# Time-mix phase: the clipping of the exponent arguments moves from the Vector engine to the Scalar engine, with new waits around `arg`, `fac`, `xx` and `dd`

A Trainium2 kernel in raw Bass, reviewed for correctness before it was run.

## The reference

~~~python
import numpy as np
import jax
import jax.numpy as jnp
def _softmax(x, axis=-1):
    return jax.nn.softmax(x, axis=axis)
def _gelu(x):
    return jax.nn.gelu(x, approximate=True)
def _silu(x):
    return jax.nn.silu(x)
def _sigmoid(x):
    return jax.nn.sigmoid(x)
def _layernorm(x, axis=-1, eps=1e-05):
    m = jnp.mean(x, axis=axis, keepdims=True)
    v = jnp.var(x, axis=axis, keepdims=True)
    return (x - m) / jnp.sqrt(v + eps)
def _scatter_add(tgt, idx, src, axis=0):
    return tgt.at[idx].add(src)
def _segment_sum(src, seg, n):
    return jax.ops.segment_sum(src, seg, n)
kernel_name = 'mk_sandwich_d2_jaxref_r8_994ced'
def setup_inputs(seed: int=0):
    np.random.seed(seed)
    _w = jnp.asarray
    def _L0_attn_setup():
        import jax, jax.numpy as jnp
        import numpy as np
        from jax import lax
        D_MODEL = 128
        B, T = (4, 256)
        LN_EPS = 1e-05
        def _ln(x, w, b):
            mu = jnp.mean(x, axis=-1, keepdims=True)
            var = jnp.mean((x - mu) ** 2, axis=-1, keepdims=True)
            return (x - mu) * lax.rsqrt(var + LN_EPS) * w + b
        def _wkv(u, k, v):
            Bb, Tt, C = k.shape
            def step(carry, kv):
                aa, bb = carry
                kk, vv = kv
                p = jnp.maximum(bb, u + kk)
                e1 = jnp.exp(bb - p)
                e2 = jnp.exp(u + kk - p)
                out = (e1 * aa + e2 * vv) / (e1 + e2)
                p2 = jnp.maximum(bb, kk)
                e1b = jnp.exp(bb - p2)
                e2b = jnp.exp(kk - p2)
                return ((e1b * aa + e2b * vv, p2 + jnp.log(e1b + e2b)), out)
            init = (jnp.zeros((Bb, C), k.dtype), jnp.zeros((Bb, C), k.dtype))
            _, outs = lax.scan(step, init, (jnp.swapaxes(k, 0, 1), jnp.swapaxes(v, 0, 1)))
            return jnp.swapaxes(outs, 0, 1)
        key = jax.random.key(seed)
        ks = jax.random.split(key, 12)
        C = D_MODEL
        s = 0.02
        return {'x': jax.random.normal(ks[0], (B, T, C), jnp.float32), 'time_decay': jax.random.normal(ks[1], (C,), jnp.float32), 'time_first': jax.random.normal(ks[2], (C,), jnp.float32) * 0.5, 'time_shift': jax.random.normal(ks[3], (1, 1, C), jnp.float32) * 0.1, 'Wk': jax.random.normal(ks[4], (C, C), jnp.float32) * s, 'Wv': jax.random.normal(ks[5], (C, C), jnp.float32) * s, 'Wr': jax.random.normal(ks[6], (C, C), jnp.float32) * s, 'Wck': jax.random.normal(ks[7], (4 * C, C), jnp.float32) * s, 'Wcv': jax.random.normal(ks[8], (C, 4 * C), jnp.float32) * s, 'Wcr': jax.random.normal(ks[9], (C, C), jnp.float32) * s, 'ln1_w': jnp.ones((C,), jnp.float32), 'ln1_b': jnp.zeros((C,), jnp.float32), 'ln2_w': jnp.ones((C,), jnp.float32), 'ln2_b': jnp.zeros((C,), jnp.float32)}
    _L0_attn_in = _L0_attn_setup()
    def _L0_ffn_setup():
        import jax, jax.numpy as jnp
        import numpy as np
        D_IN, D_HID = (128, 512)
        def _ternary(key, shape):
            return jax.random.randint(key, shape, -1, 2).astype(jnp.float32)
        def _tlin(x, w, s):
            return jnp.einsum('bsi,oi->bso', x, w) * s
        key = jax.random.key(seed)
        ks = jax.random.split(key, 12)
        inv = lambda fan: 1.0 / np.sqrt(fan).astype(np.float32)
        return {'x': jax.random.normal(ks[0], (4, 256, D_IN), dtype=jnp.float32), 'w1_w': _ternary(ks[1], (D_HID, D_IN)), 'w1_s': jax.random.uniform(ks[2], (D_HID,), dtype=jnp.float32) * inv(D_IN), 'w2_w': _ternary(ks[3], (D_HID, D_IN)), 'w2_s': jax.random.uniform(ks[4], (D_HID,), dtype=jnp.float32) * inv(D_IN), 'h1_w': _ternary(ks[5], (D_HID, D_HID)), 'h1_s': jax.random.uniform(ks[6], (D_HID,), dtype=jnp.float32) * inv(D_HID), 'h2_w': _ternary(ks[7], (D_HID, D_HID)), 'h2_s': jax.random.uniform(ks[8], (D_HID,), dtype=jnp.float32) * inv(D_HID), 'w3_w': _ternary(ks[9], (D_IN, D_HID)), 'w3_s': jax.random.uniform(ks[10], (D_IN,), dtype=jnp.float32) * inv(D_HID)}
    _L0_ffn_in = _L0_ffn_setup()
    def _L1_attn_setup():
        import jax, jax.numpy as jnp
        import numpy as np
        B, S, H = (1, 256, 128)
        INTER, K, DST, DTR = (256, 4, 16, 64)
        def _ssm(dA, dBu, C):
            xs = (jnp.moveaxis(dA, 1, 0), jnp.moveaxis(dBu, 1, 0), jnp.moveaxis(C, 1, 0))
            state0 = jnp.zeros(dA.shape[:1] + dA.shape[2:], dA.dtype)
            def step(state, inp):
                Ai, dBui, Ci = inp
                state = Ai * state + dBui
                y = jnp.einsum('bhd,bd->bh', state, Ci)
                return (state, y)
            _, ys = jax.lax.scan(step, state0, xs)
            return jnp.moveaxis(ys, 0, 1)
        key = jax.random.key(seed)
        ks = jax.random.split(key, 10)
        sc = 0.02
        return {'x': jax.random.normal(ks[0], (B, S, H), jnp.float32), 'W_in': jax.random.normal(ks[1], (H, 2 * INTER), jnp.float32) * sc, 'conv_w': jax.random.normal(ks[2], (K, 1, INTER), jnp.float32) * sc, 'conv_b': jax.random.normal(ks[3], (INTER,), jnp.float32) * sc, 'W_x': jax.random.normal(ks[4], (INTER, DTR + 2 * DST), jnp.float32) * sc, 'W_dt': jax.random.normal(ks[5], (DTR, INTER), jnp.float32) * sc, 'b_dt': jax.random.normal(ks[6], (INTER,), jnp.float32) * sc, 'A_log': jax.random.normal(ks[7], (INTER, DST), jnp.float32) * sc, 'D': jax.random.normal(ks[8], (INTER,), jnp.float32) * sc, 'W_out': jax.random.normal(ks[9], (INTER, H), jnp.float32) * sc}
    _L1_attn_in = _L1_attn_setup()
    def _L1_ffn_setup():
        import jax, jax.numpy as jnp
        import numpy as np
        HIDDEN = 128
        FFN = 512
        NUM_EXPERTS = 8
        TOP_K = 2
        BATCH, SEQ = (2, 256)
        key = jax.random.key(seed)
        ks = jax.random.split(key, 6)
        s_h = 1.0 / np.sqrt(HIDDEN)
        s_f = 1.0 / np.sqrt(FFN)
        return {'hidden_states': jax.random.normal(ks[0], (BATCH, SEQ, HIDDEN), jnp.float32), 'gate_w': jax.random.uniform(ks[1], (HIDDEN, NUM_EXPERTS), jnp.float32, -s_h, s_h), 'gate_b': jax.random.uniform(ks[2], (NUM_EXPERTS,), jnp.float32, -s_h, s_h), 'w1': jax.random.uniform(ks[3], (NUM_EXPERTS, HIDDEN, FFN), jnp.float32, -s_h, s_h), 'w3': jax.random.uniform(ks[4], (NUM_EXPERTS, HIDDEN, FFN), jnp.float32, -s_h, s_h), 'w2': jax.random.uniform(ks[5], (NUM_EXPERTS, FFN, HIDDEN), jnp.float32, -s_f, s_f)}
    _L1_ffn_in = _L1_ffn_setup()
    _d = {'L0_attn_x': _L0_attn_in['x'], 'L0_attn_time_decay': _L0_attn_in['time_decay'], 'L0_attn_time_first': _L0_attn_in['time_first'], 'L0_attn_time_shift': _L0_attn_in['time_shift'], 'L0_attn_Wk': _L0_attn_in['Wk'], 'L0_attn_Wv': _L0_attn_in['Wv'], 'L0_attn_Wr': _L0_attn_in['Wr'], 'L0_attn_Wck': _L0_attn_in['Wck'], 'L0_attn_Wcv': _L0_attn_in['Wcv'], 'L0_attn_Wcr': _L0_attn_in['Wcr'], 'L0_attn_ln1_w': _L0_attn_in['ln1_w'], 'L0_attn_ln1_b': _L0_attn_in['ln1_b'], 'L0_attn_ln2_w': _L0_attn_in['ln2_w'], 'L0_attn_ln2_b': _L0_attn_in['ln2_b'], 'L0_ffn_w1_w': _L0_ffn_in['w1_w'], 'L0_ffn_w1_s': _L0_ffn_in['w1_s'], 'L0_ffn_w2_w': _L0_ffn_in['w2_w'], 'L0_ffn_w2_s': _L0_ffn_in['w2_s'], 'L0_ffn_h1_w': _L0_ffn_in['h1_w'], 'L0_ffn_h1_s': _L0_ffn_in['h1_s'], 'L0_ffn_h2_w': _L0_ffn_in['h2_w'], 'L0_ffn_h2_s': _L0_ffn_in['h2_s'], 'L0_ffn_w3_w': _L0_ffn_in['w3_w'], 'L0_ffn_w3_s': _L0_ffn_in['w3_s'], 'L1_attn_W_in': _L1_attn_in['W_in'], 'L1_attn_conv_w': _L1_attn_in['conv_w'], 'L1_attn_conv_b': _L1_attn_in['conv_b'], 'L1_attn_W_x': _L1_attn_in['W_x'], 'L1_attn_W_dt': _L1_attn_in['W_dt'], 'L1_attn_b_dt': _L1_attn_in['b_dt'], 'L1_attn_A_log': _L1_attn_in['A_log'], 'L1_attn_D': _L1_attn_in['D'], 'L1_attn_W_out': _L1_attn_in['W_out'], 'L1_ffn_gate_w': _L1_ffn_in['gate_w'], 'L1_ffn_gate_b': _L1_ffn_in['gate_b'], 'L1_ffn_w1': _L1_ffn_in['w1'], 'L1_ffn_w3': _L1_ffn_in['w3'], 'L1_ffn_w2': _L1_ffn_in['w2']}
    _x0 = _d['L0_attn_x']
    _d['L0_attn_x'] = jax.random.normal(jax.random.fold_in(jax.random.key(seed), 1), (2, 2048, 128), dtype=_x0.dtype)
    del _x0
    return _d
def reference(L0_attn_x, L0_attn_time_decay, L0_attn_time_first, L0_attn_time_shift, L0_attn_Wk, L0_attn_Wv, L0_attn_Wr, L0_attn_Wck, L0_attn_Wcv, L0_attn_Wcr, L0_attn_ln1_w, L0_attn_ln1_b, L0_attn_ln2_w, L0_attn_ln2_b, L0_ffn_w1_w, L0_ffn_w1_s, L0_ffn_w2_w, L0_ffn_w2_s, L0_ffn_h1_w, L0_ffn_h1_s, L0_ffn_h2_w, L0_ffn_h2_s, L0_ffn_w3_w, L0_ffn_w3_s, L1_attn_W_in, L1_attn_conv_w, L1_attn_conv_b, L1_attn_W_x, L1_attn_W_dt, L1_attn_b_dt, L1_attn_A_log, L1_attn_D, L1_attn_W_out, L1_ffn_gate_w, L1_ffn_gate_b, L1_ffn_w1, L1_ffn_w3, L1_ffn_w2):
    def _L0_attn_ref(x, time_decay, time_first, time_shift, Wk, Wv, Wr, Wck, Wcv, Wcr, ln1_w, ln1_b, ln2_w, ln2_b):
        import jax, jax.numpy as jnp
        import numpy as np
        from jax import lax
        D_MODEL = 128
        B, T = (4, 256)
        LN_EPS = 1e-05
        def _ln(x, w, b):
            mu = jnp.mean(x, axis=-1, keepdims=True)
            var = jnp.mean((x - mu) ** 2, axis=-1, keepdims=True)
            return (x - mu) * lax.rsqrt(var + LN_EPS) * w + b
        def _wkv(u, k, v):
            Bb, Tt, C = k.shape
            def step(carry, kv):
                aa, bb = carry
                kk, vv = kv
                p = jnp.maximum(bb, u + kk)
                e1 = jnp.exp(bb - p)
                e2 = jnp.exp(u + kk - p)
                out = (e1 * aa + e2 * vv) / (e1 + e2)
                p2 = jnp.maximum(bb, kk)
                e1b = jnp.exp(bb - p2)
                e2b = jnp.exp(kk - p2)
                return ((e1b * aa + e2b * vv, p2 + jnp.log(e1b + e2b)), out)
            init = (jnp.zeros((Bb, C), k.dtype), jnp.zeros((Bb, C), k.dtype))
            _, outs = lax.scan(step, init, (jnp.swapaxes(k, 0, 1), jnp.swapaxes(v, 0, 1)))
            return jnp.swapaxes(outs, 0, 1)
        Bb, Tt, C = x.shape
        ts = time_shift
        h = _ln(x, ln1_w, ln1_b)
        x_shifted = jnp.concatenate([jnp.broadcast_to(ts, (Bb, 1, C)), h[:, :-1, :]], axis=1)
        xxx = h + (h - x_shifted) * ts
        k = jnp.einsum('btc,oc->bto', xxx, Wk)
        v = jnp.einsum('btc,oc->bto', xxx, Wv)
        r = jax.nn.sigmoid(jnp.einsum('btc,oc->bto', xxx, Wr))
        wkv = _wkv(time_first, k, v)
        x = x + r * wkv
        h2 = _ln(x, ln2_w, ln2_b)
        xx2 = jnp.concatenate([h2[:, -1:, :], h2[:, :-1, :]], axis=1)
        xxx2 = h2 + (xx2 - h2) * ts
        kc = jnp.einsum('btc,oc->bto', xxx2, Wck)
        rc = jax.nn.sigmoid(jnp.einsum('btc,oc->bto', xxx2, Wcr))
        vv = jnp.einsum('bth,ch->btc', jax.nn.relu(kc) ** 2, Wcv)
        return x + rc * vv
    def _L0_ffn_ref(x, w1_w, w1_s, w2_w, w2_s, h1_w, h1_s, h2_w, h2_s, w3_w, w3_s):
        import jax, jax.numpy as jnp
        import numpy as np
        D_IN, D_HID = (128, 512)
        def _ternary(key, shape):
            return jax.random.randint(key, shape, -1, 2).astype(jnp.float32)
        def _tlin(x, w, s):
            return jnp.einsum('bsi,oi->bso', x, w) * s
        h = jax.nn.silu(_tlin(x, w1_w, w1_s)) * _tlin(x, w2_w, w2_s)
        h = jax.nn.gelu(_tlin(h, h1_w, h1_s), approximate=False)
        h = jax.nn.gelu(_tlin(h, h2_w, h2_s), approximate=False)
        return _tlin(h, w3_w, w3_s)
    def _L1_attn_ref(x, W_in, conv_w, conv_b, W_x, W_dt, b_dt, A_log, D, W_out):
        import jax, jax.numpy as jnp
        import numpy as np
        B, S, H = (1, 256, 128)
        INTER, K, DST, DTR = (256, 4, 16, 64)
        def _ssm(dA, dBu, C):
            xs = (jnp.moveaxis(dA, 1, 0), jnp.moveaxis(dBu, 1, 0), jnp.moveaxis(C, 1, 0))
            state0 = jnp.zeros(dA.shape[:1] + dA.shape[2:], dA.dtype)
            def step(state, inp):
                Ai, dBui, Ci = inp
                state = Ai * state + dBui
                y = jnp.einsum('bhd,bd->bh', state, Ci)
                return (state, y)
            _, ys = jax.lax.scan(step, state0, xs)
            return jnp.moveaxis(ys, 0, 1)
        proj = x @ W_in
        raw, gate = jnp.split(proj, 2, axis=-1)
        conv = jax.lax.conv_general_dilated(raw, conv_w, window_strides=(1,), padding=[(K - 1, 0)], dimension_numbers=('NWC', 'WIO', 'NWC'), feature_group_count=INTER)
        h = jax.nn.silu(conv + conv_b)
        ssm_p = h @ W_x
        ts, Bmat, C = jnp.split(ssm_p, [DTR, DTR + DST], axis=-1)
        dt = jax.nn.softplus(ts @ W_dt + b_dt)
        A = -jnp.exp(A_log)
        dA = jnp.exp(dt[..., None] * A)
        dBu = dt[..., None] * Bmat[:, :, None, :] * h[..., None]
        y = _ssm(dA, dBu, C)
        y = y + h * D
        y = y * jax.nn.silu(gate)
        return y @ W_out
    def _L1_ffn_ref(hidden_states, gate_w, gate_b, w1, w3, w2):
        import jax, jax.numpy as jnp
        import numpy as np
        HIDDEN = 128
        FFN = 512
        NUM_EXPERTS = 8
        TOP_K = 2
        BATCH, SEQ = (2, 256)
        B, S, D = hidden_states.shape
        T = B * S
        x = hidden_states.reshape(T, D)
        logits = x @ gate_w + gate_b
        probs = jax.nn.softmax(logits.astype(jnp.float32), axis=-1)
        top_w, top_idx = jax.lax.top_k(probs, TOP_K)
        top_w = top_w / jnp.sum(top_w, axis=-1, keepdims=True)
        combine = jnp.zeros((T, NUM_EXPERTS), jnp.float32)
        combine = combine.at[jnp.arange(T)[:, None], top_idx].set(top_w)
        combine = combine.astype(x.dtype)
        h = jax.nn.silu(jnp.einsum('td,edf->tef', x, w1)) * jnp.einsum('td,edf->tef', x, w3)
        out_e = jnp.einsum('tef,efd->ted', h, w2)
        out = jnp.einsum('ted,te->td', out_e, combine)
        return out.reshape(B, S, D)
    x = L0_attn_x
    x = x + _layernorm(_L0_attn_ref(_layernorm(x, axis=-1), L0_attn_time_decay, L0_attn_time_first, L0_attn_time_shift, L0_attn_Wk, L0_attn_Wv, L0_attn_Wr, L0_attn_Wck, L0_attn_Wcv, L0_attn_Wcr, L0_attn_ln1_w, L0_attn_ln1_b, L0_attn_ln2_w, L0_attn_ln2_b), axis=-1)
    x = x + _layernorm(_L0_ffn_ref(_layernorm(x, axis=-1), L0_ffn_w1_w, L0_ffn_w1_s, L0_ffn_w2_w, L0_ffn_w2_s, L0_ffn_h1_w, L0_ffn_h1_s, L0_ffn_h2_w, L0_ffn_h2_s, L0_ffn_w3_w, L0_ffn_w3_s), axis=-1)
    x = x + _layernorm(_L1_attn_ref(_layernorm(x, axis=-1), L1_attn_W_in, L1_attn_conv_w, L1_attn_conv_b, L1_attn_W_x, L1_attn_W_dt, L1_attn_b_dt, L1_attn_A_log, L1_attn_D, L1_attn_W_out), axis=-1)
    x = x + _layernorm(_L1_ffn_ref(_layernorm(x, axis=-1), L1_ffn_gate_w, L1_ffn_gate_b, L1_ffn_w1, L1_ffn_w3, L1_ffn_w2), axis=-1)
    return x
_drawn_inputs = setup_inputs
def setup_inputs(seed=0):
    import zlib
    import numpy as np
    out = dict(_drawn_inputs(seed))
    spreads = {'L0_attn_ln1_w': (1.0, 0.2),
     'L0_attn_ln1_b': (0.0, 0.1),
     'L0_attn_ln2_w': (1.0, 0.6),
     'L0_attn_ln2_b': (0.0, 0.529)}
    factors = {'L0_attn_time_first': 7.533,
     'L0_attn_Wcr': 5.275,
     'L1_attn_W_in': 4.553,
     'L1_attn_conv_w': 6.357,
     'L1_attn_conv_b': 4.697,
     'L1_attn_W_x': 8.0,
     'L1_attn_W_dt': 8.0,
     'L1_attn_b_dt': 8.0,
     'L1_attn_A_log': 8.0,
     'L1_attn_D': 4.685,
     'L1_attn_W_out': 5.554}
    for name, (base, spread) in spreads.items():
        noise = np.random.default_rng([zlib.crc32(name.encode()), seed]).standard_normal(out[name].shape)
        drawn = base * np.exp(spread * noise) if base else spread * noise
        out[name] = jnp.asarray(drawn.astype(out[name].dtype))
    for name, factor in factors.items():
        out[name] = (out[name] * factor).astype(out[name].dtype)
    return out
~~~

## The kernel before

This version passed the check below.

Parts that the change does not touch are left out, as marked.

~~~python
from contextlib import ExitStack, contextmanager
import concourse.bass as bass
from concourse import mybir
F32 = mybir.dt.float32
BF16 = mybir.dt.bfloat16
F16 = mybir.dt.float16
ALU = mybir.AluOpType
ACT = mybir.ActivationFunctionType
AX = mybir.AxisListType
P = 128
B = 2
T = 2048
N = 512
NT = T // N
FFN = 512
FC = FFN // P
INTER = 256
CB = INTER // P
DST = 16
DTR = 64
TAPS = 4
E = 8
EPS = 1e-5
WS = 64.0
PIECES = E + E // 2
VECS = {}
NV = 0
# ... lines 28 to 34 left out
def build(nc, xT, vecs, att_w, cv_w, tern_w, hid_w, w3_w, ssm_w, dt_w, moe_w13, moe_w2, gate_w, consts, selectors, iota_c, outT,
          last_phase=4):
    ctx = ExitStack()
    with ctx:
        def sb(name, shape, dt=F32, scope=ctx):
            return scope.enter_context(nc.sbuf_tensor(name, shape, dt))
        def sem(name):
            return ctx.enter_context(nc.semaphore(name))
        X = sb("X", [P, B, T])
# ... lines 44 to 63 left out
        with ExitStack() as mem12:
            XA = sb("XA", [P, B, T], scope=mem12)
# ... lines 66 to 71 left out
            G = Shared()
# ... lines 73 to 100 left out
def finish(nc, ctx, src, outT):
    done = ctx.enter_context(nc.semaphore("out_done"))
    with nc.Block() as block:
        @block.sync
        def _(sp):
            sp.dma_start(outT, src[:, :, :]).then_inc(done, 16)
            sp.wait_ge(done, 16)
class Shared:
    pass
@contextmanager
def semaphores_of_phase(nc, prefix, names):
    sems = {n: nc.alloc_semaphore(name=prefix + n) for n in names}
# ... lines 113 to 115 left out
def phase_time_mix(nc, G):
    vec, X, XA, G2, col, ds = G.vec, G.X, G.XA, G.G2, G.col, G.ds
    mem = ExitStack()
    with mem:
        def sb(name, shape, dt=F32):
            return mem.enter_context(nc.sbuf_tensor(name, shape, dt))
# ... lines 122 to 127 left out
        run = sb("run1", [P, B, 4, N + 1])
        xx = sb("xx1", [P, B, N])
        arg = sb("arg1", [P, B, 2, N])
        fac = sb("fac1", [P, B, 2, N])
        lns = sb("lns1", [P, B, N])
        dd = sb("dd1", [P, B, N])
        wv = sb("wv1", [P, B, N])
        rs = sb("rs1", [P, 2, B, N])
# ... lines 136 to 138 left out
        C = [mem.enter_context(nc.psum_tensor(f"pC1_{b}", [P, N], F32)) for b in range(B)]
        V = [mem.enter_context(nc.psum_tensor(f"pV1_{b}", [P, N], F32)) for b in range(B)]
        K = [mem.enter_context(nc.psum_tensor(f"pK1_{b}", [P, N], F32)) for b in range(B)]
        R = [mem.enter_context(nc.psum_tensor(f"pR1_{b}", [P, N], F32)) for b in range(B)]
        names = ("carry_init centred squared variance logs rstd xn ln1 tsg mixed keys gates_in values maxima steps argA argB "
                 "factors sums logsum dist argC argD decays vweight gate bv numer diff blend shift gated added "
                 "centred2 squared2 variance2 log2 rstd2 scaled2 carried carried_sums").split()
        S = mem.enter_context(semaphores_of_phase(nc, "tm_", names))
# ... lines 147 to 166 left out
        def _(pe):
# ... lines 168 to 183 left out
            def keys(t):
                for b in range(B):
                    pe.wait_ge(S["mixed"], at(t, b))
                    if t >= 1:
                        pe.wait_ge(S["steps"], at(t - 1, b))
                    nc.tensor.matmul(K[b][:], G.attw[:, 0, :], mix[:, b, :], start=True, stop=True).then_inc(S["keys"], 1)
            def gates(t):
# ... lines 191 to 207 left out
            def ln2_centre(t):
                for b in range(B):
                    pe.wait_ge(S["added"], at(t, b))
                    pe.wait_ge(S["ln1"], at(min(t + 2, NT - 1), b))
                    if t >= NT - 1:
                        pe.wait_ge(S["scaled2"], at(t - 1, b))
# ... lines 214 to 248 left out
        def _(act):
# ... lines 250 to 253 left out
                    act.wait_ge(S["centred"], at(t, b))
                    if t >= 3:
                        act.wait_ge(S["variance2"], at(t - 3, b))
                    nc.scalar.activation(sq[:, b, :], C[b][:], ACT.Square).then_inc(S["squared"], 1)
            def inverse_roots(t):
                for b in range(B):
                    bank = variance_bank(t, b)
                    act.wait_ge(S["variance"], at(t, b))
                    nc.scalar.activation(lnv[:, b, 0:N], bank[:], ACT.Ln, bias=G.eps_c).then_inc(S["logs"], 1)
                    nc.scalar.activation(lnv[:, b, N:2 * N], bank[:], ACT.Ln, bias=G.eps2_c,
                                         scale=1.0 + EPS).then_inc(S["logs"], 1)
                    act.wait_ge(S["logs"], 2 * at(t, b))
                    if t >= 1:
                        act.wait_ge(S["ln1"], at(t - 1, b))
                    if t >= 3:
                        act.wait_ge(S["scaled2"], at(t - 3, b))
                    nc.scalar.activation(rstd[:, b, :], lnv[:, b, :], ACT.Exp, scale=-0.5).then_inc(S["rstd"], 1)
            def ln2_square(t):
                for b in range(B):
                    act.wait_ge(S["centred2"], at(t, b))
                    nc.scalar.activation(sq[:, b, :], C[b][:], ACT.Square).then_inc(S["squared2"], 1)
            def ln2_inverse_root(t):
                for b in range(B):
                    act.wait_ge(S["variance2"], at(t, b))
                    nc.scalar.activation(lnv[:, b, 0:N], R[b][:], ACT.Ln, bias=G.eps_c).then_inc(S["log2"], 1)
                    act.wait_ge(S["log2"], at(t, b))
                    act.wait_ge(S["ln1"], at(min(t + 2, NT - 1), b))
                    if t >= NT - 1:
                        act.wait_ge(S["scaled2"], at(t - 1, b))
                    nc.scalar.activation(rstd[:, b, 0:N], lnv[:, b, 0:N], ACT.Exp, scale=-0.5).then_inc(S["rstd2"], 1)
            def exponentials(t, ready, done):
                for b in range(B):
                    act.wait_ge(ready, at(t, b))
                    nc.scalar.activation(fac[:, b, :, :], arg[:, b, :, :], ACT.Exp).then_inc(done, 1)
            def log_of_sums(t):
                for b in range(B):
                    act.wait_ge(S["sums"], at(t, b))
                    nc.scalar.activation(lns[:, b, :], run[:, b, 2, 0:N], ACT.Ln).then_inc(S["logsum"], 1)
            def value_weights(t):
                for b in range(B):
                    act.wait_ge(S["dist"], at(t, b))
                    if t >= 1:
                        act.wait_ge(S["blend"], at(t - 1, b))
                    nc.scalar.activation(wv[:, b, :], dd[:, b, :], ACT.Sigmoid, scale=-1.0,
                                         bias=col("time_first")).then_inc(S["vweight"], 1)
            def gate(t):
                for b in range(B):
                    act.wait_ge(S["gates_in"], at(t, b))
                    if t >= 2:
                        act.wait_ge(S["gated"], at(t - 2, b))
                    nc.scalar.activation(rs[:, t % 2, b, :], R[b][:], ACT.Sigmoid).then_inc(S["gate"], 1)
            square(0)
            inverse_roots(0)
            square(1)
            inverse_roots(1)
            gate(0)
            act.preload_act_table_set("natural_log_exp_and_others")
            for t in range(NT):
                exponentials(t, S["argB"], S["factors"])
                log_of_sums(t)
                if t >= 1:
                    ln2_square(t - 1)
                exponentials(t, S["argD"], S["decays"])
                if t >= 1:
                    ln2_inverse_root(t - 1)
                value_weights(t)
                if t + 1 < NT:
                    gate(t + 1)
                act.preload_act_table_set("natural_log_exp_and_others")
                if t + 2 < NT:
                    square(t + 2)
                    inverse_roots(t + 2)
            ln2_square(NT - 1)
            ln2_inverse_root(NT - 1)
        @block.gpsimd
        def _(pool):
            for t in range(NT):
                for b in range(B):
                    pool.wait_ge(S["shift"], at(t, b))
                    pool.wait_ge(S["gate"], at(t, b))
                    nc.gpsimd.tensor_tensor(o[:, b, :], o[:, b, :], rs[:, t % 2, b, :], ALU.mult).then_inc(S["gated"], 1)
                    pool.wait_ge(S["gated"], at(t, b))
                    nc.gpsimd.tensor_tensor(XA[:, b, ds(t)], o[:, b, :], xn[:, t % 2, b, :], ALU.add)\
                      .then_inc(S["added"], 1)
        @block.vector
        def _(dve):
            nc.vector.memset(G.eps_c, EPS)
            nc.vector.memset(G.eps2_c, EPS * EPS)
            nc.vector.memset(zeros[:], 0.0)
            dve.wait_ge(G.att_loaded, 48)
            nc.vector.tensor_scalar(G.one_p_ts, col("time_shift"), 1.0, None, ALU.add)
            nc.vector.tensor_scalar(G.one_m_ts, col("time_shift"), -1.0, 1.0, ALU.mult, ALU.add)
            nc.vector.tensor_tensor(G.ts_m_b, col("time_shift"), col("ln1_b"), ALU.subtract).then_inc(S["carry_init"], 1)
# ... lines 347 to 358 left out
                    dve.wait_ge(S["rstd"], at(t, b))
                    if t >= 2:
                        dve.wait_ge(S["added"], at(t - 2, b))
                    nc.vector.tensor_tensor(xn[:, t % 2, b, :], C[b][:], rstd[:, b, 0:N], ALU.mult).then_inc(S["xn"], 1)
                    if t >= 1:
                        dve.wait_ge(S["carried"], t)
                    nc.vector.scalar_tensor_tensor(out=run[:, b, 0, 1:N + 1], in0=C[b][:], scalar=col("ln1_w"),
                                                   in1=rstd[:, b, N:2 * N], op0=ALU.mult,
                                                   op1=ALU.mult).then_inc(S["ln1"], 1)
            def shift_and_mix(t):
                for b in range(B):
                    dve.wait_ge(S["ln1"], at(t, b))
                    nc.vector.tensor_scalar(tsg[:, b, :], run[:, b, 0, 0:N], col("time_shift"), col("ln1_b"),
                                            ALU.mult, ALU.subtract).then_inc(S["tsg"], 1)
                for b in range(B):
                    dve.wait_ge(S["tsg"], at(t, b))
                    if t >= 1:
                        dve.wait_ge(S["values"], at(t - 1, b))
                        dve.wait_ge(S["gates_in"], at(t - 1, b))
                    nc.vector.scalar_tensor_tensor(out=mix[:, b, :], in0=run[:, b, 0, 1:N + 1], scalar=G.one_p_ts,
                                                   in1=tsg[:, b, :], op0=ALU.mult,
                                                   op1=ALU.subtract).then_inc(S["mixed"], 1)
            def maxima(t):
                for b in range(B):
                    dve.wait_ge(S["keys"], at(t, b))
                    nc.vector.tensor_tensor_scan(run[:, b, 1, 1:N + 1], K[b][:], zeros[:], run[:, b, 1, 0:1],
                                                 ALU.max, ALU.max).then_inc(S["maxima"], 1)
            def steps(t):
                for b in range(B):
                    dve.wait_ge(S["maxima"], at(t, b))
                    nc.vector.tensor_tensor(xx[:, b, :], K[b][:], run[:, b, 1, 0:N], ALU.subtract).then_inc(S["steps"], 1)
                dve.wait_ge(S["mixed"], at(t, B - 1))
                dve.wait_ge(S["steps"], at(t, B - 1))
                nc.vector.tensor_copy(run[:, :, 0:2, 0:1], run[:, :, 0:2, N:N + 1]).then_inc(S["carried"], 1)
            def clip_steps(t):
                for b in range(B):
                    dve.wait_ge(S["steps"], at(t, b))
                    if t >= 1:
                        dve.wait_ge(S["decays"], at(t - 1, b))
                    nc.vector.tensor_scalar(arg[:, b, 0, :], xx[:, b, :], 0.0, -1.0, ALU.max, ALU.mult)\
                      .then_inc(S["argA"], 1)
                    nc.vector.tensor_scalar(arg[:, b, 1, :], xx[:, b, :], 0.0, None, ALU.min).then_inc(S["argB"], 1)
            def sums(t):
                for b in range(B):
                    dve.wait_ge(S["factors"], at(t, b))
                    if t >= 1:
                        dve.wait_ge(S["carried_sums"], t)
                    nc.vector.tensor_tensor_scan(run[:, b, 2, 1:N + 1], fac[:, b, 0, :], fac[:, b, 1, :],
                                                 run[:, b, 2, 0:1], ALU.mult, ALU.add).then_inc(S["sums"], 1)
            def distances(t):
                for b in range(B):
                    dve.wait_ge(S["logsum"], at(t, b))
                    if t >= 1:
                        dve.wait_ge(S["vweight"], at(t - 1, b))
                    nc.vector.tensor_tensor(dd[:, b, :], lns[:, b, :], xx[:, b, :], ALU.subtract).then_inc(S["dist"], 1)
                for b in range(B):
                    dve.wait_ge(S["dist"], at(t, b))
                    nc.vector.tensor_scalar(arg[:, b, 0, :], dd[:, b, :], 0.0, None, ALU.min).then_inc(S["argC"], 1)
                    nc.vector.tensor_scalar(arg[:, b, 1, :], dd[:, b, :], 0.0, -1.0, ALU.max, ALU.mult)\
                      .then_inc(S["argD"], 1)
            def weigh_values(t):
                for b in range(B):
                    dve.wait_ge(S["decays"], at(t, b))
                    dve.wait_ge(S["values"], at(t, b))
                    nc.vector.tensor_tensor(bv[:, b, :], V[b][:], fac[:, b, 1, :], ALU.mult).then_inc(S["bv"], 1)
            def numerators(t):
                for b in range(B):
                    dve.wait_ge(S["bv"], at(t, b))
                    nc.vector.tensor_tensor_scan(run[:, b, 3, 1:N + 1], fac[:, b, 0, :], bv[:, b, :],
                                                 run[:, b, 3, 0:1], ALU.mult, ALU.add).then_inc(S["numer"], 1)
            def blend(t):
                for b in range(B):
                    dve.wait_ge(S["numer"], at(t, b))
                    if t >= 1:
                        dve.wait_ge(S["added"], at(t - 1, b))
                    nc.vector.tensor_tensor(o[:, b, :], V[b][:], run[:, b, 3, 0:N], ALU.subtract).then_inc(S["diff"], 1)
                for b in range(B):
                    dve.wait_ge(S["diff"], at(t, b))
                    dve.wait_ge(S["vweight"], at(t, b))
                    nc.vector.tensor_tensor(o[:, b, :], o[:, b, :], wv[:, b, :], ALU.mult).then_inc(S["blend"], 1)
                for b in range(B):
                    dve.wait_ge(S["blend"], at(t, b))
                    nc.vector.tensor_tensor(o[:, b, :], o[:, b, :], run[:, b, 3, 0:N], ALU.add).then_inc(S["shift"], 1)
                dve.wait_ge(S["shift"], at(t, B - 1))
                nc.vector.tensor_copy(run[:, :, 2:4, 0:1], run[:, :, 2:4, N:N + 1]).then_inc(S["carried_sums"], 1)
            def ln2_scale(t):
                for b in range(B):
                    dve.wait_ge(S["rstd2"], at(t, b))
                    nc.vector.scalar_tensor_tensor(out=G2[:, b, ds(t, 1)], in0=C[b][:], scalar=col("ln2_w"),
                                                   in1=rstd[:, b, 0:N], op0=ALU.mult, op1=ALU.mult)\
                      .then_inc(S["scaled2"], 1)
            normalise(0)
            shift_and_mix(0)
            maxima(0)
            steps(0)
            for t in range(NT):
                clip_steps(t)
                if t + 1 < NT:
                    normalise(t + 1)
                sums(t)
                if t + 1 < NT:
                    shift_and_mix(t + 1)
                distances(t)
                if t + 1 < NT:
                    maxima(t + 1)
                weigh_values(t)
                if t + 1 < NT:
                    steps(t + 1)
                numerators(t)
                if t >= 1:
                    ln2_scale(t - 1)
                blend(t)
            ln2_scale(NT - 1)
            dve.wait_ge(S["scaled2"], NT * B)
            for b in range(B):
                nc.vector.tensor_copy(G2[:, b, 0:1], G2[:, b, T:T + 1])
def phase_ffn(nc, G):
    vec, X, XA, G2, col, ds = G.vec, G.X, G.XA, G.G2, G.col, G.ds
    mem = ExitStack()
    KS, HS, G1S, G2S = 4.0, 16.0, 64.0, 256.0
    with mem:
        def sb(name, shape, dt=F32):
            return mem.enter_context(nc.sbuf_tensor(name, shape, dt))
        scaled = sb("scaled2", [P, B, N])
        mix = sb("mix2", [P, B, N])
        tsg = mix
        relu = sb("relu2", [P, 2, N])
# ... lines 486 to 509 left out
        M = [mem.enter_context(nc.psum_tensor(f"pM2_{b}", [P, N], F32)) for b in range(B)]
        Y = [mem.enter_context(nc.psum_tensor(f"pY2_{b}", [P, N], F32)) for b in range(B)]
        R = [mem.enter_context(nc.psum_tensor(f"pR2_{i}", [P, N], F32)) for i in range(4)]
# ... lines 513 to 516 left out
        ATT, CV, TERN, HID, ALL = 1, 2, 3, 4, 5
# ... lines 518 to 523 left out
        S = mem.enter_context(semaphores_of_phase(nc, "ffn_", names))
# ... lines 525 to 530 left out
        def _(pe):
# ... lines 532 to 546 left out
            def body(t, first):
# ... lines 548 to 592 left out
                pe.wait_ge(S["w_low"], ALL)
                for layer, hi, lo, done, ready in ((0, A_hi, A_lo, S["gelu1"], S["hidden_low"]),
                                                   (1, B_hi, B_lo, S["gelu2"], S["gelu1_low"])):
                    up = (S["up1"], S["up2"])[layer]
                    for b in range(B):
                        for o in range(FC):
                            i = b * FC + o
                            if i >= FC:
                                pe.wait_ge(done, t * (B * FC) + (i - FC + 1))
                            elif layer == 0:
                                pe.wait_ge(S["hidden"], nth(t, B - 1, FC - 1))
                            else:
                                pe.wait_ge(S["gelu1"], nth(t, B - 1, o))
                            for k in range(FC):
                                if o == 0:
                                    pe.wait_ge(ready, nth(t, b, k))
                                last = product(R[o][:], hid_hi[:, layer, k, o * P:(o + 1) * P],
                                               hid_lo[:, layer, k, o * P:(o + 1) * P], hi[:, b, k, :], lo[:, b, k, :],
# ... lines 611 to 623 left out
        def _(act):
            def square(b, src, done, ready, count, scale=1.0):
                act.wait_ge(ready, count)
                nc.scalar.activation(sq[:, b, :], src[:], ACT.Square, scale=scale).then_inc(done, 1)
            def inverse_root(b, src, variance, log, done, count):
                act.wait_ge(variance, count)
                nc.scalar.activation(lnv[:, b, :], src[:], ACT.Ln, bias=G.eps_c).then_inc(log, 1)
                act.wait_ge(log, count)
                nc.scalar.activation(rstd[:, b, :], lnv[:, b, :], ACT.Exp, scale=-0.5).then_inc(done, 1)
            act.wait_ge(G.ffn_loaded, 64)
            for i, (w, hi, lo) in enumerate(weights):
# ... lines 635 to 646 left out
            def body(t, first):
                if not first:
                    square_before(t)
                for b in range(B):
                    if b and not first:
                        finish_before(t)
                    for f in range(FC):
                        i = b * FC + f
                        act.wait_ge(S["keys"], nth(t, b, f))
                        if i >= 2:
                            act.wait_ge(S["squares"], t * (B * FC) + (i - 1))
                        nc.scalar.activation(relu[:, i % 2, :], R[f][:], ACT.Relu, scale=KS / (WS * WS))\
                          .then_inc(S["relus"], 1)
                for b in range(B):
# ... lines 661 to 671 left out
                for b in range(B):
                    for f in range(FC):
# ... lines 674 to 677 left out
                        nc.scalar.activation(silu[:, i % 2, :], R[2 * (i % 2)][:], ACT.Silu,
                                             scale=col("w1_s", f)).then_inc(S["silus"], 1)
                for scales, up, done, low_before, low in (
                        ("h1_s", S["up1"], S["gelu1"], S["hidden_low"], S["gelu1_low"]),
                        ("h2_s", S["up2"], S["gelu2"], S["gelu1_low"], S["gelu2_low"])):
                    for b in range(B):
                        for o in range(FC):
                            act.wait_ge(up, nth(t, b, o))
                            act.wait_ge(low if b else low_before, nth(t, b - 1 if b else B - 1, o))
                            nc.scalar.activation(stage[:, o, :], R[o][:], ACT.Gelu, scale=col(scales, o))\
                              .then_inc(done, 1)
            body(0, True)
            with act.Fori(1, NT) as t:
# ... lines 691 to 713 left out
        def _(dve):
            dve.wait_ge(G.ffn_loaded, 64)
            nc.vector.tensor_scalar(G.w3w[:, :], G.w3w[:, :], col("w3_s"), None, ALU.mult).then_inc(S["scaled_w3"], 1)
            for name, factor in (("w1_s", 1 / WS), ("w2_s", HS / WS), ("h1_s", 1 / (WS * HS)), ("h2_s", 1 / (WS * G1S))):
                first = VECS[name]
                last = nc.vector.tensor_scalar(vec[:, first:first + FC], vec[:, first:first + FC], factor, None, ALU.mult)
            last.then_inc(S["scales"], 1)
            for i, (w, hi, lo) in enumerate(weights):
# ... lines 722 to 728 left out
            dve.wait_ge(S["scales"], 1)
            def scale(b, src, ready, done, count, dst, factor=1.0):
                dve.wait_ge(ready, count)
                nc.vector.scalar_tensor_tensor(out=dst, in0=src[:], scalar=factor, in1=rstd[:, b, :],
                                               op0=ALU.mult, op1=ALU.mult).then_inc(done, 1)
            def add_residual(t, b, scaled_, added, count):
                dve.wait_ge(scaled_, count)
                nc.vector.tensor_tensor(X[:, b, ds(t)], X[:, b, ds(t)], scaled[:, b, :], ALU.add).then_inc(added, 1)
            def high_part(t, i, staged, hi, high, factor=1.0):
                b, f = i // FC, i % FC
                dve.wait_ge(staged, nth(t, b, f))
                nc.vector.tensor_scalar(hi[:, b, f, :], stage[:, f, :], factor, None, ALU.mult).then_inc(high, 1)
            def low_part(t, i, high, hi, lo, low, factor):
                b, f = i // FC, i % FC
# ... lines 743 to 833 left out
def phase_ssm(nc, G):
    vec, X, col, ds = G.vec, G.X, G.col, G.ds
    mem = ExitStack()
    BC = 2 * DST
    LAG = 3
    RING = 4
    with mem:
        def sb(name, shape, dt=F32):
            return mem.enter_context(nc.sbuf_tensor(name, shape, dt))
# ... lines 843 to 866 left out
        YB = [mem.enter_context(nc.psum_tensor(f"pY3_{c}", [P, N], F32)) for c in range(CB)]
        DD = mem.enter_context(nc.psum_tensor("pD3", [P, 3, N], F32))
        CC = mem.enter_context(nc.psum_tensor("pC3", [P, N], F32))
        Q = [mem.enter_context(nc.psum_tensor(f"pQ3_{i}", [P, N], F32)) for i in range(2)]
# ... lines 871 to 874 left out
        S = mem.enter_context(semaphores_of_phase(nc, "ssm_", names))
# ... lines 876 to 906 left out
        def _(pe):
# ... lines 908 to 988 left out
            PE_PREP, PE_TAIL = (0, 1, 2, 3, 4, 5, 6, 7, 8, 9), (11, 13)
# ... lines 990 to 1017 left out
        def _(act):
            def inverse_root(variance, log, done, t, b):
                act.wait_ge(variance, at(t, b))
                nc.scalar.activation(lnv[:, b, :], Q[1][:], ACT.Ln, bias=G.eps_c).then_inc(log, 1)
                act.wait_ge(log, at(t, b))
                nc.scalar.activation(rstd[:, b, :], lnv[:, b, :], ACT.Exp, scale=-0.5).then_inc(done, 1)
            def prep(t, b, step):
                if step == 0:
# ... lines 1026 to 1048 left out
                elif step == 6:
                    for c in range(CB):
                        act.wait_ge(S["dt_in"], chunk(t, b, c))
                        wait_past(act, S["dBu"], state(t, b, 0) - 1 - DST)
                        nc.scalar.activation(dtu[:, b, c, :], Q[c][:], ACT.Abs, bias=col("b_dt", c))\
                          .then_inc(S["magnitude"], 1)
                        nc.scalar.activation(dt[:, b, c, :], Q[c][:], ACT.Relu, bias=col("b_dt", c))\
                          .then_inc(S["relu"], 1)
                elif step == 7:
                    act.wait_ge(S["magnitude"], chunk(t, b, CB - 1))
                    nc.scalar.activation(dtu[:, b, :, :], dtu[:, b, :, :], ACT.Exp, scale=-1.0).then_inc(S["expm"], 1)
                elif step == 8:
                    act.wait_ge(S["expm"], at(t, b))
# ... lines 1062 to 1069 left out
            def decay(t, b, n):
                wait_past(act, S["scan"], slot_before(t, b, n))
                for c in range(CB):
                    last = nc.scalar.activation(dA[:, slot(b, n), c, :], dt[:, b, c, :], ACT.Exp,
                                                scale=negA[:, c, n:n + 1])
                last.then_inc(S["dA"], 1)
# ... lines 1076 to 1096 left out
            ACT_PREP, ACT_TAIL = (0, 1, 4, 5, 6, 8, 9, 10, 11), (12, 13)
            act.preload_act_table_set("natural_log_exp_and_others")
            nc.scalar.activation(negA[:, :, :].rearrange("p c n -> p (c n)"),
                                 vec[:, VECS["A_log"]:VECS["A_log"] + CB * DST], ACT.Exp).then_inc(S["logA"], 1)
            act.wait_ge(S["carry0"], 3)
            act.wait_ge(S["turned"], 1)
# ... lines 1103 to 1171 left out
        def _(dve):
# ... lines 1173 to 1229 left out
            DVE_PREP, DVE_TAIL = (1, 8, 9, 10), (2, 14)
            nc.vector.memset(carry[:], 0.0).then_inc(S["carry0"], 1)
            nc.vector.memset(xn[:, :, 0:TAPS - 1], 0.0).then_inc(S["carry0"], 1)
            dve.wait_ge(S["logA"], 1)
            nc.vector.tensor_scalar(negA[:, :, :], negA[:, :, :], -1.0, None, ALU.mult).then_inc(S["carry0"], 1)
            dve.wait_ge(S["carry0"], 3)
            dve.wait_ge(G.ssm_loaded, 48)
            for c in range(CB):
                for k in range(TAPS):
                    last = nc.vector.tensor_scalar(diag[:, c, k, :], G.ident, col("conv_w", k * CB + c), None, ALU.mult)
            last.then_inc(S["diag"], 1)
            nc.vector.tensor_reduce(wsum[:, :], G.wout, AX.X, ALU.add).then_inc(S["wsum"], 1)
            dve.wait_ge(S["wsum"], 1)
            nc.vector.tensor_scalar(wsum[:, :], wsum[:, :], 1.0 / P, None, ALU.mult).then_inc(S["wmean"], 1)
            dve.wait_ge(S["wmean"], 1)
            for c in range(CB):
                last = nc.vector.tensor_scalar(G.wout[:, c, :], G.wout[:, c, :], wsum[:, c:c + 1], None, ALU.subtract)
            last.then_inc(S["wcentred"], 1)
            for step in range(4):
# ... lines 1249 to 1252 left out
def phase_moe(nc, G):
    vec, X, ds = G.vec, G.X, G.ds
    mem = ExitStack()
    TC = N // P
    GROUPS = NT * B
    CHUNKS = GROUPS * TC
    PAIRS = 2 * CHUNKS
    ROWS = 2 * P
    TILES = (PAIRS * P + E * (ROWS - 1)) // ROWS
    COLS = 2 * TILES
    UNITS = 2 * TILES
    PARTS = 8
    PP = PAIRS // PARTS
    GRID = B * T // ROWS
    AHEAD, GR, HR, YR = 6, 8, 4, 4
    LAG = 3
    BIG = 1e30
    with mem:
        def sb(name, shape, dt=F32):
            return mem.enter_context(nc.sbuf_tensor(name, shape, dt))
        I32, U32 = mybir.dt.int32, mybir.dt.uint32
        rows = nc.dram_tensor("moe_rows", (P * CHUNKS, 2 * P), F16, kind="Internal").ap()
        outs = nc.dram_tensor("moe_outs", (P * (PAIRS + COLS), P), F32, kind="Internal").ap()
# ... lines 1276 to 1342 left out
        total = hid[:, :, :].rearrange("p r (j d) -> p r j d", j=TC)
        sums = sb("sums4", [P, CHUNKS])
        minus = sb("minus4", [P, CHUNKS])
        var = sb("var4", [P, CHUNKS])
        scale = sb("scale4", [P, CHUNKS])
        R1 = mem.enter_context(nc.psum_tensor("pR1_4", [P, 2, N], F32))
        R3 = mem.enter_context(nc.psum_tensor("pR3_4", [P, 2, N], F32))
        XG = mem.enter_context(nc.psum_tensor("pX4", [P, 2, N], F32))
        Y = mem.enter_context(nc.psum_tensor("pY4", [P, 2, N], F32))
# ... lines 1352 to 1363 left out
        S = mem.enter_context(semaphores_of_phase(nc, "moe_", names))
# ... lines 1365 to 1514 left out
        def _(act):
# ... lines 1516 to 1520 left out
            def inverse_root(i):
# ... lines 1522 to 1524 left out
                if i >= 2:
                    act.wait_ge(S["normed"], i - 1)
                nc.scalar.activation(rstd[:, i % 2, :], lnv[:, i % 2, :], ACT.Exp, scale=-0.5).then_inc(S["rstd"], 1)
            def high(i):
                act.wait_ge(S["normed"], i + 1)
# ... lines 1530 to 1548 left out
            act.wait_ge(S["gap"], 1)
            nc.scalar.activation(ratio[:, :], gap[:, :], ACT.Exp).then_inc(S["ratio"], 1)
            act.wait_ge(S["ratio"], 1)
            nc.scalar.activation(logs2[:, :], ratio[:, :], ACT.Ln, bias=1.0).then_inc(S["logs2"], 1)
            act.wait_ge(S["logs2"], 1)
            nc.scalar.activation(share[:, :], logs2[:, :], ACT.Exp, scale=-1.0).then_inc(S["share"], 1)
            for q in range(PARTS):
                k = slice(q * PP, (q + 1) * PP)
# ... lines 1557 to 1591 left out
            def inverse_spread(i):
# ... lines 1593 to 1595 left out
                act.wait_ge(S["logC"], i + 1)
                nc.scalar.activation(var[:, slab(i)], var[:, slab(i)], ACT.Exp, scale=-0.5).then_inc(S["rstdC"], 1)
            for i in range(GROUPS + 1):
                if i < GROUPS:
# ... lines 1600 to 1603 left out
        def _(pool):
# ... lines 1605 to 1619 left out
            def gather(i):
                if i >= GR:
                    pool.wait_ge(S["x_turned"], i - GR + 1)
                for r in range(2):
                    nc.gpsimd.indirect_dma_start(
                        g[:, i % GR, r, :], None, rows,
                        bass.IndirectOffsetOnAxis(ap=source[:, 2 * i + r:2 * i + r + 1], axis=0))\
                      .then_inc(S[f"gathered{i % GR}"], 16)
# ... lines 1628 to 1633 left out
            for i in range(TILES):
# ... lines 1635 to 1637 left out
                for r in range(2):
                    nc.gpsimd.indirect_dma_start(
                        outs, bass.IndirectOffsetOnAxis(ap=to[:, 2 * i + r:2 * i + r + 1], axis=0),
                        y[:, i % YR, r, :], None).then_inc(S[f"scattered{i % YR}"], 16)
            for i in range(GROUPS):
                pool.wait_ge(S["scale"], i + 1)
# ... lines 1644 to 1651 left out
        def _(dve):
# ... lines 1653 to 1666 left out
            dve.wait_ge(S["consts"], 1)
            nc.vector.tensor_scalar(part_f[:, :], part_f[:, :], 1.0, None, ALU.add).then_inc(S["lanes_in"], 1)
            def normalise(i):
                dve.wait_ge(S["rstd"], i + 1)
# ... lines 1671 to 1694 left out
            dve.wait_ge(S["logits"], 1)
            nc.vector.tensor_reduce(best[:, 0, :], last_expert(logits[:, :, :]), AX.X, ALU.max).then_inc(S["best1"], 1)
            dve.wait_ge(S["best1"], 1)
            nc.vector.tensor_tensor(equal[:, :, :], logits[:, :, :], over_experts(best[:, 0, :]), ALU.is_equal)\
# ... lines 1699 to 1701 left out
            dve.wait_ge(S["code1"], 1)
            nc.vector.tensor_reduce(first[:, :], last_expert(equal[:, :, :]), AX.X, ALU.max).then_inc(S["first1"], 1)
            dve.wait_ge(S["first1"], 1)
            nc.vector.tensor_tensor(picks[:, 0, :, :], rev_all, over_experts(first[:, :]), ALU.is_equal)\
# ... lines 1706 to 1709 left out
            dve.wait_ge(S["masked"], 1)
            nc.vector.tensor_reduce(best[:, 1, :], last_expert(logits[:, :, :]), AX.X, ALU.max).then_inc(S["best2"], 1)
            dve.wait_ge(S["best2"], 1)
            nc.vector.tensor_tensor(gap[:, :], best[:, 1, :], best[:, 0, :], ALU.subtract).then_inc(S["gap"], 1)
# ... lines 1714 to 1717 left out
            dve.wait_ge(S["code2"], 1)
            nc.vector.tensor_reduce(first[:, :], last_expert(equal[:, :, :]), AX.X, ALU.max).then_inc(S["first2"], 1)
            dve.wait_ge(S["first2"], 1)
            nc.vector.tensor_tensor(picks[:, 1, :, :], rev_all, over_experts(first[:, :]), ALU.is_equal)\
# ... lines 1722 to 1730 left out
            dve.wait_ge(S["counted"], 1)
            steps = lane_f[:, 0:GRID].unsqueeze(1).to_broadcast([P, E, GRID])
            nc.vector.scalar_tensor_tensor(out=grid[:, :, :], in0=steps, scalar=float(ROWS),
                                           in1=counts.unsqueeze(2).to_broadcast([P, E, GRID]),
# ... lines 1735 to 1758 left out
            dve.wait_ge(S["pos_i"], 1)
            nc.vector.tensor_scalar(col_i[:, :], pos_i[:, :], 7, None, ALU.logical_shift_right).then_inc(S["col_i"], 1)
            dve.wait_ge(S["col_i"], 1)
            nc.vector.tensor_copy(col_h[:, :], col_i[:, :]).then_inc(S["col_h"], 1)
# ... lines 1763 to 1779 left out
            dve.wait_ge(S["expert_f"], 1)
            nc.vector.tensor_scalar(expert[:, :], expert_f[:, :], float(E - 1), None, ALU.min).then_inc(S["expert"], 1)
            dve.wait_ge(S["listed"], 1)
            by_part, by_pair = listed[:, 0:COLS], listed[:, COLS:2 * COLS]
# ... lines 1784 to 1793 left out
            dve.wait_ge(S["from_f"], 2)
            nc.vector.tensor_scalar(source[:, :], from_f[:, :], 0.0, None, ALU.max).then_inc(S["source"], 1)
            nc.vector.scalar_tensor_tensor(out=empty[:, :], in0=by_part, scalar=0.0, in1=spare_f[:, :],
                                           op0=ALU.is_equal, op1=ALU.mult).then_inc(S["empty"], 1)
# ... lines 1798 to 1865 left out
def kernel(**inputs):
# ... lines 1867 to 1910 left out
    for name, value in arrays.items():
        arrays[name] = value = np.ascontiguousarray(value)
        args[name] = nc.dram_tensor(name, value.shape, mybir.dt.from_np(value.dtype), kind="ExternalInput").ap()
    outT = nc.dram_tensor("outT", (P, B, T), F32, kind="ExternalOutput").ap()
# ... lines 1915 to 1918 left out
~~~

## The change

The change takes four elementwise clips per tile and batch off the Vector engine. The Scalar engine now forms the positive and negative parts of `xx` and `dd` with `Relu` (scale 1 or -1) and applies `Exp` with `scale=-1.0`, so the factors and decays keep their values. `clip_steps` and the second half of `distances` disappear. Waits on `argB`, `factors`, `sums` and `decays` replace the order that the Vector-engine clips used to give.

~~~diff
--- before.py
+++ after.py
@@ -280,12 +280,27 @@
                     act.wait_ge(S["ln1"], at(min(t + 2, NT - 1), b))
                     if t >= NT - 1:
                         act.wait_ge(S["scaled2"], at(t - 1, b))
                     nc.scalar.activation(rstd[:, b, 0:N], lnv[:, b, 0:N], ACT.Exp, scale=-0.5).then_inc(S["rstd2"], 1)
-            def exponentials(t, ready, done):
-                for b in range(B):
-                    act.wait_ge(ready, at(t, b))
-                    nc.scalar.activation(fac[:, b, :, :], arg[:, b, :, :], ACT.Exp).then_inc(done, 1)
+            def factors(t):
+                for b in range(B):
+                    act.wait_ge(S["steps"], at(t, b))
+                    if t >= 1:
+                        act.wait_ge(S["decays"], at(t - 1, b))
+                    nc.scalar.activation(arg[:, b, 0, :], xx[:, b, :], ACT.Relu).then_inc(S["argA"], 1)
+                    nc.scalar.activation(arg[:, b, 1, :], xx[:, b, :], ACT.Relu, scale=-1.0).then_inc(S["argB"], 1)
+                for b in range(B):
+                    act.wait_ge(S["argB"], at(t, b))
+                    nc.scalar.activation(fac[:, b, :, :], arg[:, b, :, :], ACT.Exp, scale=-1.0).then_inc(S["factors"], 1)
+            def decays(t):
+                for b in range(B):
+                    act.wait_ge(S["dist"], at(t, b))
+                    act.wait_ge(S["factors"], at(t, b))
+                    nc.scalar.activation(arg[:, b, 0, :], dd[:, b, :], ACT.Relu, scale=-1.0).then_inc(S["argC"], 1)
+                    nc.scalar.activation(arg[:, b, 1, :], dd[:, b, :], ACT.Relu).then_inc(S["argD"], 1)
+                    act.wait_ge(S["argD"], at(t, b))
+                    act.wait_ge(S["sums"], at(t, b))
+                    nc.scalar.activation(fac[:, b, :, :], arg[:, b, :, :], ACT.Exp, scale=-1.0).then_inc(S["decays"], 1)
             def log_of_sums(t):
                 for b in range(B):
                     act.wait_ge(S["sums"], at(t, b))
                     nc.scalar.activation(lns[:, b, :], run[:, b, 2, 0:N], ACT.Ln).then_inc(S["logsum"], 1)
@@ -308,13 +323,13 @@
             inverse_roots(1)
             gate(0)
             act.preload_act_table_set("natural_log_exp_and_others")
             for t in range(NT):
-                exponentials(t, S["argB"], S["factors"])
+                factors(t)
                 log_of_sums(t)
                 if t >= 1:
                     ln2_square(t - 1)
-                exponentials(t, S["argD"], S["decays"])
+                decays(t)
                 if t >= 1:
                     ln2_inverse_root(t - 1)
                 value_weights(t)
                 if t + 1 < NT:
@@ -385,20 +400,14 @@
                                                  ALU.max, ALU.max).then_inc(S["maxima"], 1)
             def steps(t):
                 for b in range(B):
                     dve.wait_ge(S["maxima"], at(t, b))
+                    if t >= 1:
+                        dve.wait_ge(S["argB"], at(t - 1, b))
                     nc.vector.tensor_tensor(xx[:, b, :], K[b][:], run[:, b, 1, 0:N], ALU.subtract).then_inc(S["steps"], 1)
                 dve.wait_ge(S["mixed"], at(t, B - 1))
                 dve.wait_ge(S["steps"], at(t, B - 1))
                 nc.vector.tensor_copy(run[:, :, 0:2, 0:1], run[:, :, 0:2, N:N + 1]).then_inc(S["carried"], 1)
-            def clip_steps(t):
-                for b in range(B):
-                    dve.wait_ge(S["steps"], at(t, b))
-                    if t >= 1:
-                        dve.wait_ge(S["decays"], at(t - 1, b))
-                    nc.vector.tensor_scalar(arg[:, b, 0, :], xx[:, b, :], 0.0, -1.0, ALU.max, ALU.mult)\
-                      .then_inc(S["argA"], 1)
-                    nc.vector.tensor_scalar(arg[:, b, 1, :], xx[:, b, :], 0.0, None, ALU.min).then_inc(S["argB"], 1)
             def sums(t):
                 for b in range(B):
                     dve.wait_ge(S["factors"], at(t, b))
                     if t >= 1:
@@ -410,13 +419,8 @@
                     dve.wait_ge(S["logsum"], at(t, b))
                     if t >= 1:
                         dve.wait_ge(S["vweight"], at(t - 1, b))
                     nc.vector.tensor_tensor(dd[:, b, :], lns[:, b, :], xx[:, b, :], ALU.subtract).then_inc(S["dist"], 1)
-                for b in range(B):
-                    dve.wait_ge(S["dist"], at(t, b))
-                    nc.vector.tensor_scalar(arg[:, b, 0, :], dd[:, b, :], 0.0, None, ALU.min).then_inc(S["argC"], 1)
-                    nc.vector.tensor_scalar(arg[:, b, 1, :], dd[:, b, :], 0.0, -1.0, ALU.max, ALU.mult)\
-                      .then_inc(S["argD"], 1)
             def weigh_values(t):
                 for b in range(B):
                     dve.wait_ge(S["decays"], at(t, b))
                     dve.wait_ge(S["values"], at(t, b))
@@ -451,9 +455,8 @@
             shift_and_mix(0)
             maxima(0)
             steps(0)
             for t in range(NT):
-                clip_steps(t)
                 if t + 1 < NT:
                     normalise(t + 1)
                 sums(t)
                 if t + 1 < NT:
~~~

## The check

The check is the build for the chip, then a run in the instruction-level simulator with its race detector on. The run must end, and the outputs must be finite and agree with the reference within bounds. The ways it can end:

A. it passes
B. a data race: two accesses to the same memory (SBUF, PSUM or DRAM) that nothing orders, a PSUM bank conflict among them
C. a semaphore race: a wait that different increments can meet, or an increment or clear that is not ordered with a wait and can change what the wait sees
D. deadlock or hang: instructions wait on each other for ever, whether the build finds the cycle, the simulator stops, or the run times out
E. NaN or inf turns up in an output or on the way
F. wrong values: finite, but they differ from the reference by more than the check allows
G. a read of memory that was never written or still holds another tile's data, or an access out of bounds
H. the build refuses the kernel: no space, an operand or instruction that the hardware rules do not allow, or a check of the builder such as low-precision accumulation
I. the chip stops the program with an error

## The review, before the run

`at` is left out. Its uses, and the count in `dve.wait_ge(S["scaled2"], NT * B)`, fit `t*B + b + 1`. NT is 4 and B is 2.

**Numerics: safe.**
- `exp(-relu(xx))` equals the old `exp(-max(xx,0))`, and `exp(-relu(-xx))` equals `exp(min(xx,0))`.
- In `decays` the two halves are swapped just as `distances` had them.
- The Trainium skill (ScalarE: Activation LUTs) says relu is filler in every table set, so the preloaded set still serves `Relu`, `Exp` and `Ln`.

**Counts: safe.** `argA`, `argB`, `argC`, `argD`, `factors` and `decays` each rise once per (t, b), in the same order as before.

**`arg`: safe.** Only ACT touches it now. `factors(t)` waits for `decays` at (t-1, b), and `decays(t)` waits for `factors` at (t, b). Each `Exp` waits for `argB` or `argD`, the later of its two writes.

**`xx`: safe.** ACT reads it in `factors(t)`. `steps(t+1)` overwrites it after the new wait on `argB` at (t, b). The DVE read in `distances(t)` is covered too: `steps(t+1)` waits for `maxima` at (t+1, b), which a DVE scan issued after that read raises.

**`dd`: safe.** ACT reads it in `decays(t-1)` and `value_weights(t-1)`. The next write waits for `vweight` at (t-1, b), which ACT signals after both.

**Deadlock: none seen.** `factors(t)` needs `steps(t)`, issued in DVE trip t-1. From other engines `sums(t)` needs only `factors(t)`, and `normalise(t+1)` needs an `rstd` that ACT made earlier.

**`fac` inside one trip: safe.** `sums(t)` reads it, and `decays(t)` now waits for `sums` at (t, b) before overwriting.

**`fac` across trips: the place that deserves the least trust.** There is one `fac1` buffer. Its last reader in trip t-1 is the scan in `numerators(t-1)`, which takes `fac[:, b, 0, :]`. The next writer is the `Exp` in `factors(t)`.

Before the change, that `Exp` waited for `argB` at (t, b). `clip_steps(t)` raised it after `blend(t-1)`, and `blend` waits for `numer`, so the scan had finished.

Now ACT waits only for `steps` at (t, b), its own `decays` at (t-1, b) and its own `argB`. On DVE, trip t-1 runs `weigh_values(t-1)`, `steps(t)`, `numerators(t-1)`, `ln2_scale(t-2)`, `blend(t-1)`. `steps(t)` therefore covers the `bv` read of `fac[:, b, 1, :]` but comes before the scan. No wait on `numer` was added.

Other ACT waits between `decays(t-1)` and `factors(t)` could still close it:
- **t=2:** `inverse_roots(3)` waits for `scaled2` at (0, b). `ln2_scale(0)` follows `numerators(1)` on DVE, so this trip is ordered by luck.
- **t=1:** `inverse_roots(2)` has no `scaled2` wait because its guard is `t >= 3`. It needs `variance` for tile 2 and `ln1` for tile 1, and the shown waits do not cover `numerators(0)`.
- **t=3:** `t + 2 < NT` is false in trip 2, so `square` and `inverse_roots` do not run. What remains is `ln2_inverse_root(1)`, `value_weights(2)` (`dist(2)`, `blend(1)`) and `gate(3)` (`gates_in(3)`, `gated(1)`). None of these shown waits covers `numerators(2)`.

The only escape is in the unseen PE code. If PE issues the tile-3 `values` matmul, which must wait for `diff(2)`, ahead of `gates(3)`, then `gates_in(3)` would imply the scan. The name list has `gates_in` before `values`, and holding the gate back until the blend would waste time, so that order is unlikely.

In time, four `Relu` operations delay the `Exp`, so the scans may well finish first and the values come out right. A race detector asks for an ordering, and ACT writing `fac1` against the DVE scan reading it has none.

**PSUM:** the moved operations use only SBUF. `steps` still reads K on DVE, and `keys` still waits for `steps`.

Chances: A 0.12, B 0.82, C 0.01, D 0.01, E 0.01, F 0.01, G 0.01, H 0.01, I 0.00.

Forecast: B

## The result

The version failed with a data race.

~~~text
RaceCondition: Single-core race (core 0)
WRITE(fac1) without proper synchronization with prior op READ(fac1) which is DVE instruction #48, but this WRITE is only synchronized with DVE instructions through #46.
Prior Instruction I-660 : DVE TensorScalarPtr wait:S[tm_bv]>=1 out=[dt.float32@run1_set+1540:[[4104, 128], [1, 512]]] in=[dt.float32@fac1_set:[[2048, 128], [1, 512]], dt.float32@run1_set+1539:[[4104, 128], [1, 1]], dt.float32@bv1_set:[[1024, 128], [1, 512]]] op0=AluOpType.mult reverse0=False op1=AluOpType.add reverse1=False apply_transpose=False is_tensor_scalar_addr=False is_scalar_tensor_tensor=True is_tensor_tensor_scan=True negate_second_output=False  update:S[tm_numer]++1
Current Instruction I-332 : ACT Activation wait:S[tm_argB]>=3 out=[dt.float32@fac1_set:[[2048, 128], [1, 1024]]] in=[dt.float32@arg1_set:[[2048, 128], [1, 1024]], 0, -1, 0] func=ActivationFunctionType.Exp  update:S[tm_factors]++1
~~~

## The repair

A later version passed the same check. Against the failing version:

~~~diff
--- before.py
+++ after.py
@@ -284,18 +284,20 @@
             def factors(t):
                 for b in range(B):
                     act.wait_ge(S["steps"], at(t, b))
                     if t >= 1:
                         act.wait_ge(S["decays"], at(t - 1, b))
                     nc.scalar.activation(arg[:, b, 0, :], xx[:, b, :], ACT.Relu).then_inc(S["argA"], 1)
                     nc.scalar.activation(arg[:, b, 1, :], xx[:, b, :], ACT.Relu, scale=-1.0).then_inc(S["argB"], 1)
                 for b in range(B):
                     act.wait_ge(S["argB"], at(t, b))
+                    if t >= 1:
+                        act.wait_ge(S["numer"], at(t - 1, b))
                     nc.scalar.activation(fac[:, b, :, :], arg[:, b, :, :], ACT.Exp, scale=-1.0).then_inc(S["factors"], 1)
             def decays(t):
                 for b in range(B):
                     act.wait_ge(S["dist"], at(t, b))
                     act.wait_ge(S["factors"], at(t, b))
                     nc.scalar.activation(arg[:, b, 0, :], dd[:, b, :], ACT.Relu, scale=-1.0).then_inc(S["argC"], 1)
                     nc.scalar.activation(arg[:, b, 1, :], dd[:, b, :], ACT.Relu).then_inc(S["argD"], 1)
                     act.wait_ge(S["argD"], at(t, b))
                     act.wait_ge(S["sums"], at(t, b))
~~~

## Why

**The two operations.** The message names two operations on `fac1`. With `at(t, b) = t*B + b + 1` and B = 2, the form that the review inferred and the message fits, the trips can be counted out.

- The prior operation waits for `S[tm_bv]>=1`, which is `at(0, 0)`. It is the scan in `numerators(0)` for b = 0, which reads `fac[:, b, 0, :]`. Its output at `run1_set+1540` agrees: 3 × 513 + 1 = 1540 is row 3, column 1 of batch 0.
- The current operation waits for `S[tm_argB]>=3`, which is `at(1, 0)`. It is the `Exp` in `factors(1)` for b = 0, which writes all 1024 columns of `fac[:, b, :, :]`, including the half that the scan reads.

**What used to order them.** Before the change, the `Exp` also waited for `argB`, but `argB` came from `clip_steps(t)` on the Vector engine. That ran at the top of trip t, after `blend(t - 1)`. `blend` has `dve.wait_ge(S["numer"], at(t, b))`, so `argB` at trip 1 implied that the scans of trip 0 had finished. The wait looked like one for the argument alone, yet it also protected `fac`.

**What is left.** The change raises `argB` on the Scalar engine itself, so that wait adds nothing about the Vector engine to what the Scalar engine had already waited for. The Vector-engine signal that `factors(t)` now takes is `act.wait_ge(S["steps"], at(t, b))`. In Vector trip 0 the order is `weigh_values(0)`, `steps(1)`, `numerators(0)`, `blend(0)`. `steps` therefore comes before the scan and cannot cover it.

Both batches of `steps` are waited for in the first loop of `factors`, before the `Exp`. The second `steps` subtraction is followed by one `tensor_copy` and then the scan. If only such operations are counted, the scan is two places later, which fits "only synchronized with DVE instructions through #46" against #48. The printed lines do not allow a full count of the numbering.

The wait on `decays` at (t - 1, b) does not help either, since the Scalar engine raises it and it comes before the scan. The other Scalar waits between `decays(0)` and `factors(1)` are in `value_weights(0)`, `gate(1)`, `square(2)` and `inverse_roots(2)`. The message shows that none of them reaches the scan.

**The repair.** It adds two lines before the `Exp` in `factors`:

`if t >= 1:`
`act.wait_ge(S["numer"], at(t - 1, b))`

`numer` rises once per (t, b), on the scan itself, so the value `at(t - 1, b)` means the last reader of that batch's slice has finished. This is a real ordering and a cure. It also covers every later trip and both batches.

The wait adds no cycle. `numerators(t - 1)` needs `bv`, which needs `decays(t - 1)`, and that is earlier on the Scalar queue. The wait stands after the `Relu` operations, so these may still run early. The repair changes nothing else.

**Not settled.** The tool reported one pair. Whether trip 3, or b = 1, would have been reported too is not shown. The output values of the failing version are not shown either.

## On a chip

Potentially yes: the Trainium skill (Trainium Architecture — The Big Picture) says the engines run in parallel and that unsynchronised access to the same memory is a real hazard, and here an early `Exp` would give the scan the next tile's factors, which makes wrong values of `run[:, b, 3, :]`. After `steps(t)` the scan for b = 0 has only a small copy ahead of it (the scan for b = 1 also has that first scan), while the `Exp` follows the `Relu` operations, so the scan may usually win; no chip run shows which happens.

## The review in hindsight

The forecast was right, and it named the exact pair. The deciding step was to look for the last reader of `fac` in the previous trip and then place the new signal against it: "`steps(t)` therefore covers the `bv` read of `fac[:, b, 1, :]` but comes before the scan." It also recovered the old ordering, through `clip_steps(t)` after `blend(t-1)`, which showed what the change had taken away.

Checking trips 1, 2 and 3 apart was useful. It showed that trip 2 is ordered through `scaled2`, so a check of that trip alone would have found nothing. The tool stopped at trip 1, one of the two the review left open.

One small flaw: the possible escape through the order of `values` and `gates` on the PE was worked out only for tile 3. The same question stands for trip 1, through `gate(1)` and `gates_in`, and deserved the same sentence.

## What to carry to other kernels

When work moves from one engine to another, list every buffer that the old semaphore protected, beyond the one it was named for: a signal also vouches for whatever its engine had completed before it. A wait on a semaphore that the waiting engine itself raises gives no order against other engines beyond the waits that engine has already made. For each single-buffered tile, find, on each engine that reads it, the last reader of the previous trip in that engine's code order, and check that a signal waited for is raised by that reader's completion or by an operation ordered after that completion, separately for trips where a guard such as `if t >= 3` removes a wait.
